# A change to a kernel

A Trainium2 kernel in raw Bass. Each change is traced through the code before it is run; then its result is given, and at the end why.

## The inputs

The reference program's inputs, by name, type and shape:

~~~text
x: float32 [8, 112, 256]
ctx_768: float32 [8, 375, 192]
mask_BxS2_bf1: bool [8, 375]
L0_attn_Wq: float32 [256, 512]
L0_attn_Wkv: float32 [256, 1024]
L0_attn_Wout: float32 [512, 256]
L0_attn_lambda_q1: float32 [32]
L0_attn_lambda_k1: float32 [32]
L0_attn_lambda_q2: float32 [32]
L0_attn_lambda_k2: float32 [32]
L0_attn_gamma: float32 [64]
L0_xattn_Wq: float32 [256, 256]
L0_xattn_bq: float32 [256]
L0_xattn_Wk: float32 [192, 256]
L0_xattn_bk: float32 [256]
L0_xattn_Wv: float32 [192, 256]
L0_xattn_bv: float32 [256]
L0_xattn_Wo: float32 [256, 256]
L0_xattn_bo: float32 [256]
L0_ffn_w_up: float32 [8, 1024, 256]
L0_ffn_w_down: float32 [8, 256, 1024]
L0_ffn_b_up: float32 [8, 1024]
L0_ffn_b_down: float32 [8, 256]
L0_ffn_w_router: float32 [8, 256]
L1_attn_Wq: float32 [256, 256]
L1_attn_bq: float32 [256]
L1_attn_Wk: float32 [256, 256]
L1_attn_bk: float32 [256]
L1_attn_Wv: float32 [256, 256]
L1_attn_bv: float32 [256]
L1_attn_Wo: float32 [256, 256]
L1_attn_bo: float32 [256]
L1_xattn_Wq: float32 [256, 256]
L1_xattn_Wk: float32 [192, 256]
L1_xattn_Wv: float32 [192, 256]
L1_xattn_Wo: float32 [256, 256]
L1_ffn_gate_w: float32 [256, 8]
L1_ffn_gate_b: float32 [8]
L1_ffn_w1: float32 [8, 256, 1024]
L1_ffn_b1: float32 [8, 1024]
L1_ffn_w2: float32 [8, 1024, 256]
L1_ffn_b2: float32 [8, 256]
L2_attn_Wq: float32 [256, 256]
L2_attn_bq: float32 [256]
L2_attn_Wk: float32 [256, 256]
L2_attn_bk: float32 [256]
L2_attn_Wv: float32 [256, 256]
L2_attn_bv: float32 [256]
L2_attn_Wo: float32 [256, 256]
L2_attn_bo: float32 [256]
L2_xattn_Wq: float32 [256, 256]
L2_xattn_bq: float32 [256]
L2_xattn_Wk: float32 [192, 256]
L2_xattn_bk: float32 [256]
L2_xattn_Wv: float32 [192, 256]
L2_xattn_bv: float32 [256]
L2_xattn_Wo: float32 [256, 256]
L2_xattn_bo: float32 [256]
L2_xattn_ln_gamma: float32 [256]
L2_xattn_ln_beta: float32 [256]
L2_ffn_rhs: float32 [256, 256]
L3_attn_w_qkv: float32 [768, 256]
L3_attn_w_out: float32 [256, 256]
L3_attn_b_out: float32 [256]
L3_attn_random_features: float32 [64, 16]
L3_xattn_Wq: float32 [256, 256]
L3_xattn_bq: float32 [256]
L3_xattn_Wk: float32 [192, 256]
L3_xattn_bk: float32 [256]
L3_xattn_Wv: float32 [192, 256]
L3_xattn_bv: float32 [256]
L3_xattn_W1: float32 [256, 512]
L3_xattn_b1: float32 [512]
L3_xattn_W2: float32 [512, 256]
L3_xattn_b2: float32 [256]
L3_ffn_w1_w: float32 [1024, 256]
L3_ffn_w1_s: float32 [1024]
L3_ffn_w2_w: float32 [1024, 256]
L3_ffn_w2_s: float32 [1024]
L3_ffn_h1_w: float32 [1024, 1024]
L3_ffn_h1_s: float32 [1024]
L3_ffn_h2_w: float32 [1024, 1024]
L3_ffn_h2_s: float32 [1024]
L3_ffn_w3_w: float32 [256, 1024]
L3_ffn_w3_s: float32 [256]
~~~

## The kernel

This version passes the check below. Parts that the changes do not touch are left out, as marked.

~~~python
import math
from contextlib import ExitStack
import numpy as np
import concourse.bass as bass
from concourse import mybir
F32 = mybir.dt.float32
BF16 = mybir.dt.bfloat16
F32R = mybir.dt.float32r
U32 = mybir.dt.uint32
U8 = mybir.dt.uint8
ALU = mybir.AluOpType
# ... lines 12 to 18 stand in the diff
LN_EPS = 1e-5
# ... lines 20 to 26 left out
        self.name, self.ctx = name, False
# ... lines 28 to 30 left out
        self.at, n = {}, 0
        for key, width in cols:
# ... lines 33 to 38 left out
        self.ctx = True
# ... lines 40 to 48 left out
        self.at, n = {}, 0
        for key, width in cols:
# ... lines 51 to 55 left out
        self.name, self.ctx = name, False
# ... lines 57 to 59 left out
        self.at, n = {}, 0
        for key, width in cols:
# ... lines 62 to 66 left out
        self.name, self.ctx, self.rope = name, False, rope
# ... lines 68 to 71 left out
        self.at, n = {}, 0
        for key, width in cols:
# ... lines 74 to 86 left out
SUBS = [
    Diff("L0_attn"),
    Cross("L0_xattn", clip=True),
    Ffn("L0_ffn", dn=8),
    Turned("L1_attn", rope=True),
    Cross("L1_xattn", mask=True),
# ... lines 93 to 103 left out
    _s.index = _i
# ... lines 105 to 110 left out
SLOT_COLS = [max(a.cols for a in ATTNS if a.slot == s) for s in range(2)]
RSLOTS, RCOLS = 4, 2048
# ... lines 113 to 124 left out
    for key, width in parts:
# ... lines 126 to 135 left out
        self.eng, self.sem, self.base, self.length, self.n = eng, sem, base, length, 0
# ... lines 137 to 141 left out
def decoder(nc, ctxT, mask, x, consts, ffn_small, packs, ring_dram, moe_up, moe_dn, out):
    ctx = ExitStack()
    with ctx:
        def sb(name, shape, dt=F32):
            return ctx.enter_context(nc.sbuf_tensor(name, shape, dt))
        def sem(name):
            return ctx.enter_context(nc.semaphore(name))
        cst = sb("cst", [128, CONST_COLS])
        ffs = sb("ffs", [128, FFN_COLS])
        wat = [sb(f"wat{s}", [128, SLOT_COLS[s]]) for s in range(2)]
# ... lines 152 to 162 left out
        def carve(arena, name):
            at = [0]
            def take(rows, *dims):
                n = int(np.prod(dims))
                a = arena[0:rows, at[0]:at[0] + n]
                at[0] += n
                assert at[0] <= arena.shape[1], (name, at[0])
                if len(dims) == 1:
                    return a
                names = "abcd"[:len(dims)]
                sizes = {k: v for k, v in zip(names, dims)}
# ... lines 174 to 180 stand in the diff
        rv = sb("rv", [T, 2, HEADS])
        lamt = sb("lamt", [T, 40])
        c_lo = sb("c_lo", [T, 2, HEADS])
        with ExitStack() as turn:
            def shared(name, shape, dt=F32):
                return turn.enter_context(nc.sbuf_tensor(name, shape, dt))
            mlpw = shared("mlpw", [128, 2, RCOLS])
            big = shared("big", [128, 14336])
            arena = shared("arena", [128, 12950])
            take = carve(big, "big cross")
# ... lines 191 to 199 stand in the diff
            n_sq = take(T, DM)
            n_rk = take(KT, 2, 2, 3)
# ... lines 202 to 233 left out
            d_v = take(T, 2, 8, 65)
            d_r = take(T, 8, 2)
            d_t = take(T, 2, 8, 64)
            d_on = take(T, 8, 64)
# ... lines 238 to 243 stand in the diff
            top = take(T, B, 8)
# ... lines 245 to 262 left out
        with ExitStack() as turn:
            def shared(name, shape, dt=F32):
                return turn.enter_context(nc.sbuf_tensor(name, shape, dt))
# ... lines 266 to 276 left out
        with ExitStack() as turn:
            def shared(name, shape, dt=F32):
# ... lines 279 to 293 stand in the diff
            diag = take(128, 2, 128)
            rsb = take(T, DM)
# ... lines 296 to 301 stand in the diff
            a, n = CONST_AT[key]
            return cst[0:rows, a:a + n]
        def f(key, rows=128):
            a, n = FFN_AT[key]
            return ffs[0:rows, a:a + n]
        def w(sub, key, rows=128):
            a, n = sub.at[key]
            return wat[sub.slot][0:rows, a:a + n]
# ... lines 310 to 313 left out
        land_in = [sem(f"land_in{i}") for i in range(2)]
        first_in = sem("first_in")
        ctx_in = [sem("ctx_in0"), sem("ctx_in1")]
        out_done = sem("out_done")
        passed = {e.engine: sem(f"passed_{n}") for n, e in (("sp", nc.sync), ("dve", nc.vector), ("pool", nc.gpsimd))}
# ... lines 319 to 321 left out
        am_ready, at_ready, ap_done = sem("am_ready"), sem("at_ready"), sem("ap_done")
# ... lines 323 to 331 stand in the diff
        xln_ready, xres_done = sem("xln_ready"), sem("xres_done")
        xt_ready, xt_done = sem("xt_ready"), sem("xt_done")
        lam_step, lam_exp = sem("lam_step"), sem("lam_exp")
        v_zero = sem("v_zero")
# ... lines 336 to 342 stand in the diff
        xrow_in, wup_in, wdn_in = ([sem(f"{k}_in{i}") for i in range(3)] for k in ("xrow", "wup", "wdn"))
# ... lines 344 to 350 left out
        glu_done = sem("glu_done")
# ... lines 352 to 358 stand in the diff
        cv_ready, cv_done = sem("cv_ready"), sem("cv_done")
# ... lines 360 to 366 left out
        crow_ready, cclip_in = sem("crow_ready"), sem("cclip_in")
# ... lines 368 to 376 stand in the diff
# ... lines 377 to 390 left out
        def wait_weights(eng, sub):
            eng.wait_ge(weights_in[sub.slot], 16 * (sub.order // 2 + 1))
# ... lines 393 to 416 left out
        def _(sp):
            sp.dma_start(cst[:, :], consts).then_inc(consts_in, 16)
            sp.dma_start(x_res[:, :, :], x.rearrange("b t d -> t b d")).then_inc(x_in, 16)
# ... lines 420 to 426 stand in the diff
            def pieces(sub, first, items):
                sp.wait_ge(cpv_done, at(ATTNS[7], "c4", B - 1, GROUPS))
                for i, item in enumerate(items):
                    for half in range(2):
                        j = first + 2 * i + half
                        sp.wait_ge(w_split, START + j - 1)
                        sp.dma_start(landing[:, half, :], ring_dram[item, :, half * PIECE:(half + 1) * PIECE])\
                            .then_inc(land_in[half], 16)
            def expert_tiles(sub):
                n = sub.index // 3
                sp.wait_ge(table_ready, n + 1)
# ... lines 438 to 471 left out
                sp.wait_ge(sent, 16 * B * sum(PICKS[:n + 1]))
# ... lines 473 to 477 left out
                for i in range(count):
# ... lines 479 to 483 left out
# ... lines 484 to 489 stand in the diff
                        sp.wait_ge(cv_ready, at(sub, "c3", b - 2, 3))
                        apart(sp)
                    elif sub.index > 1:
                        sp.wait_ge(cv_ready, at(SUBS[sub.index - 3], "c3", B - 1, 3))
                    if sub.mask:
                        if not first:
# ... lines 496 to 505 stand in the diff
                    for j in range(4):
                        sp.dma_start(wat[0][:, j * PIECE:(j + 1) * PIECE], ring_dram[RING_GLU + j // 2, :, j % 2 * PIECE:(j % 2 + 1) * PIECE])\
# ... lines 508 to 512 left out
            def next_weights(sub):
                if sub.order + 2 < len(ATTNS):
                    sp.wait_ge(xt_ready, xt_at(sub, B - 1))
                    nxt = ATTNS[sub.order + 2]
                    sp.dma_start(wat[sub.slot][:, 0:nxt.cols], packs[nxt.order]).then_inc(weights_in[nxt.slot], 16)
# ... lines 518 to 534 left out
        def _(pe):
# ... lines 536 to 597 left out
            def diff(sub):
# ... lines 599 to 645 left out
# ... lines 646 to 652 stand in the diff
                            mm = pe.matmul(bank[h // 3][0:T, 65 * (s % 6):65 * (s % 6) + 65], a_pt[:, s % 4, s // 4, :], d_v[:, p, h, :],
# ... lines 654 to 656 left out
                def output_columns_d(b):
                    pe.wait_ge(dn_scaled, START + b + 1)
# ... lines 659 to 661 left out
                    mm.then_inc(dnT_ready, 1)
                def project_out(b):
                    pe.wait_ge(dnT_done, START + b + 1)
# ... lines 665 to 832 left out
            def linear(sub):
# ... lines 834 to 860 left out
                def keys_values(b, p):
                    pe.wait_ge(sv_done, at(sub, "s1", b, 1))
                    for i in range(4):
                        pe.wait_ge(ap_done, at(sub, "s4", b, i + 1))
                        for m in range(2):
                            r = 4 * m + i
                            mm = pe.matmul(bank[5][:, 64 * r:64 * r + 64], l_e[0:T, i, 2 * T + 128 * m:2 * T + 128 * m + 128],
# ... lines 868 to 874 stand in the diff
                    for g in range(4):
                        for half in range(2):
                            r = 2 * g + half
# ... lines 878 to 881 left out
                pe.wait_ge(dn_done, START + SUBS[sub.index - 1].base["dn"] + B)
# ... lines 883 to 931 left out
            def cross(sub):
# ... lines 933 to 941 stand in the diff
                    for m in range(2):
                        for k in range(2):
                            mm = pe.matmul(out[:, m * T:(m + 1) * T], wq[:, k, 128 * m:128 * m + 128],
                                           xT[:, k, bass.ds(b * T, T)], start=(k == 0), stop=(k == 1))
                    mm.then_inc(cq_ready, 1)
# ... lines 947 to 960 stand in the diff
# ... lines 961 to 1012 left out
# ... lines 1013 to 1018 stand in the diff
# ... lines 1019 to 1040 left out
                def step(b, g, p, back, more, one, two):
# ... lines 1042 to 1154 left out
                    if routing and isinstance(b, int) and b >= B - 2:
# ... lines 1156 to 1164 stand in the diff
                    for k in range(2):
                        mm = pe.matmul(bank[4][0:T, 0:DM], xTb[:, p, k, :], wq[:, k, :], start=(k == 0), stop=(k == 1))
# ... lines 1167 to 1171 left out
                    mm.then_inc(cq_ready, 1)
# ... lines 1173 to 1181 stand in the diff
                    for t in range(3):
                        for m in range(2):
                            mm = pe.matmul(out[0:KT, 64 * t:64 * t + 64], n_ksq[:, m, t * KT:(t + 1) * KT], c("ones")[:, 0:64],
# ... lines 1185 to 1193 stand in the diff
                        pe.wait_ge(cqm_ready, at(sub, "c1", b, 1))
# ... lines 1195 to 1204 left out
                def values(b, p):
                    pe.wait_ge(cot_in, at(sub, "t1", b, 0))
                    pe.wait_ge(v_zero, 2)
                    pe.wait_ge(cv_done, at(sub, "c3", b, 3))
                    pe.wait_ge(nexp_done, START + 12 * b + 12)
                    for i in range(4):
                        for t in range(3):
                            for j in range(4):
                                h = head_in(i, j)
                                mm = pe.matmul(OT[32 * j:32 * j + 32, i * T:(i + 1) * T], vbuf[:, p, t, 32 * h:32 * h + 32],
# ... lines 1215 to 1220 stand in the diff
                keys(0, 0, 1, bank[5])
# ... lines 1222 to 1352 left out
            def quantised(sub):
                pe.wait_ge(xt_done, xt_at(SUBS[sub.index - 1], B - 1))
                pe.wait_ge(rq_step, 9)
                for m in range(2):
                    pe.matmul(bank[1][0:T, 128 * m:128 * m + 128], c("ones"), diag[:, m, :], start=True, stop=True)
# ... lines 1358 to 1365 stand in the diff
                        warm(OT, 256)
# ... lines 1367 to 1460 left out
        def _(act):
            for s, n in ((dk_done, 0), (dsq_ready, 0), (dnT_done, 0), (lsq_ready, 0), (ln_root_done, 0), (sv_done, 0), (ap_done, 0), (lkv_low, 0), (xt_done, 0), (up_done, 0),
                         (q_done, 0), (cq_done, 0), (ck_done, 0), (cv_done, 0), (cexp_done, 0), (ct0_done, 0),
                         (chid_done, 0), (nexp_done, 0)):
                act.sem_inc(s, START)
# ... lines 1466 to 1469 left out
            def value_rows(sub, b, p):
                act.wait_ge(v_zero, 2)
# ... lines 1472 to 1474 left out
            def queries_keys(sub, b, p, func):
                act.wait_ge(sp_ready, at(sub, "s1", b, 1))
                for s, key in enumerate(("bq", "bk")):
                    for m in range(2):
# ... lines 1479 to 1484 stand in the diff
                    nc.scalar.copy(d_x[:, p, 0, :, :], bank[4][:, 0:4 * T].rearrange("p (c n) -> p c n", c=4)).then_inc(sp_done, 1)
                def keys(b, p):
                    act.wait_ge(dk_ready, START + b + 1)
                    nc.scalar.copy(d_x[:, p, 1, :, :], bank[5][:, 0:4 * T].rearrange("p (c n) -> p c n", c=4)).then_inc(dk_done, 1)
                def value_rows(b, p):
                    act.wait_ge(sv_ready, at(sub, "s1", b, 1))
                    nc.scalar.copy(d_v[:, p, :, 0:64], OT[0:T, :].rearrange("p (h e) -> p h e", h=8)).then_inc(sv_done, 1)
# ... lines 1492 to 1506 left out
                def step(b, g, p, back, more, one, two):
# ... lines 1508 to 1517 left out
                    if back[0]:
# ... lines 1519 to 1524 stand in the diff
                queries_keys(sub, 0, 0, ACT.Exp)
                value_rows(sub, 0, 0)
                def step(b, g, p, back, more, one, two):
                    if more:
                        queries_keys(sub, b + 1, 1 - p, ACT.Exp)
# ... lines 1530 to 1535 stand in the diff
# ... lines 1536 to 1543 left out
                def step(b, g, p, back, more, one, two):
# ... lines 1545 to 1548 left out
                    if two:
# ... lines 1550 to 1555 stand in the diff
                    act.wait_ge(sp_done, at(sub, "s1", b, 1))
                    nc.scalar.activation(l_sq.rearrange("p (s m n) -> p s m n", s=2, m=2), l_x[:, :, :, 0:T], ACT.Square)\
# ... lines 1558 to 1564 left out
                def exps(b, groups):
                    for i in groups:
# ... lines 1567 to 1578 stand in the diff
                lengths(0)
                table_of(ACT.Exp)
                def step(b, g, p, back, more, one, two):
# ... lines 1582 to 1591 left out
                    if more:
                        table_of(ACT.Sqrt)
# ... lines 1594 to 1599 stand in the diff
# ... lines 1600 to 1740 left out
            def new_rows(sub):
# ... lines 1742 to 1750 stand in the diff
# ... lines 1751 to 1791 left out
        def _(dve):
# ... lines 1793 to 1829 left out
            def residual(sub, b, p):
                dve.wait_ge(cxb_ready, at(sub, "y1", b, 1))
# ... lines 1832 to 1837 stand in the diff
# ... lines 1838 to 1846 left out
                def values_in(b):
                    parts = [(k, slice(3 * k, min(3 * k + 3, 8)), min(3, 8 - 3 * k)) for k in range(3)]
# ... lines 1849 to 1879 left out
                def step(b, g, p, back, more, one, two):
# ... lines 1881 to 1889 left out
                    if two:
                        stats(sub, b - 2, p, 0)
# ... lines 1892 to 1897 stand in the diff
# ... lines 1898 to 1906 left out
                def step(b, g, p, back, more, one, two):
# ... lines 1908 to 1919 left out
                    if back[0]:
# ... lines 1921 to 1926 stand in the diff
# ... lines 1927 to 1953 left out
                def step(b, g, p, back, more, one, two):
# ... lines 1955 to 1972 left out
                    if one:
# ... lines 1974 to 1983 stand in the diff
# ... lines 1984 to 1989 left out
                def step(b, g, p, back, more, one, two):
# ... lines 1991 to 2000 left out
                    if one:
# ... lines 2002 to 2007 stand in the diff
# ... lines 2008 to 2016 left out
                def key_sums(b, p):
                    dve.wait_ge(nk_summed, START + b + 1)
                    dve.tensor_scalar(n_rk[:, p, 0, :], bank[4][0:KT, 0:192].rearrange("p (t e) -> p t e", e=64)[:, :, 0], 1e-24, None, ALU.max).then_inc(nk_ready, 1)
# ... lines 2020 to 2057 left out
            def split(high, low, src, high_done, count, done):
                dve.tensor_copy(high, src).then_inc(high_done, 1)
                dve.wait_ge(high_done, count)
                dve.tensor_tensor(low, src, high.bitcast(F32), ALU.subtract).then_inc(done, 1)
            def split_weights(j, k):
                half, pair = k % 2, k // 2 % 2
                cols = slice(half * PIECE, (half + 1) * PIECE)
                src = landing[:, half, :]
                if j < 4:
# ... lines 2067 to 2073 stand in the diff
                return a.unsqueeze(2).to_broadcast([T, rows.stop - rows.start, k])
            def route_read(n, c):
# ... lines 2076 to 2085 left out
                dve.sem_inc(route_in, 1)
# ... lines 2087 to 2377 left out
            def quantised(sub):
# ... lines 2379 to 2388 left out
                    ins = dve.tensor_scalar(rqf[:, m, :], rT_[:, m, :], qs[:, m, 5:6], MAGIC, ALU.mult, ALU.add)
# ... lines 2390 to 2396 stand in the diff
                    def quantise(k, p):
# ... lines 2398 to 2506 left out
        def _(pool):
            for s in (d_pool, am_ready, acos_done, sx_ready, ln_pool, xres_done, cqm_ready, cxb_ready, clo_ready, cclip_done, nk_squared,
                      nk_root):
                pool.sem_inc(s, START)
# ... lines 2511 to 2517 stand in the diff
# ... lines 2518 to 2531 left out
            def rows_for(sub, b, p):
# ... lines 2533 to 2535 left out
                nc.gpsimd.tensor_copy(xTb[:, p, :, :], xT[:, :, bass.ds(b * T, T)]).then_inc(sx_ready, 1)
# ... lines 2537 to 2541 left out
            def diff(sub):
                def root(b):
# ... lines 2544 to 2546 left out
# ... lines 2547 to 2553 stand in the diff
# ... lines 2554 to 2610 left out
            def linear(sub):
                wait_weights(pool, sub)
# ... lines 2613 to 2619 stand in the diff
# ... lines 2620 to 2627 left out
            def send_rows(n, t0, t1):
                c = next(i for i, run in enumerate(CHUNKS) if run[0] <= t0 < run[1])
                pool.wait_ge(clear_done, 16 * (REGIONS // 8))
                pool.wait_ge(slot_ready, len(CHUNKS) * n + c + 1)
                wait_xres(pool, SUBS[3 * n + 2], t1 - 1)
# ... lines 2633 to 2775 left out
def _columns_of(vector, rows=128):
    return np.ascontiguousarray(vector.reshape(-1, rows).T)
def _chunks(weight, rows=128):
    k, n = weight.shape[0] // rows, weight.shape[1]
# ... lines 2780 to 2785 stand in the diff
def _pack(sub, parts):
    out = np.zeros((128, sub.cols), np.float32)
# ... lines 2788 to 2795 left out
    for key, a in parts.items():
        at, n = sub.at[key]
# ... lines 2798 to 2815 left out
def kernel(**inputs):
# ... lines 2817 to 2820 left out
    for key, value in (("ident", np.eye(128)), ("iota", np.broadcast_to(np.arange(8), (128, 8))),
                       ("causal", np.tril(np.ones((128, 128)))[:, 0:T]), ("ones", np.ones((128, T))),
                       ("eps", np.full((128, 1), LN_EPS)), ("floor", np.full((128, 1), -CLAMP)),
                       ("minus_half", np.full((128, 8), -0.5)), ("plus_half", np.full((128, 8), 0.5)),
                       ("tile", np.broadcast_to(np.arange(max(TILES)), (128, max(TILES)))),
                       ("region", np.broadcast_to(np.arange(8) * REGION * ROWS - 1.0, (128, 8)))):
        at, n = CONST_AT[key]
# ... lines 2828 to 2830 left out
        at, n = FFN_AT[key]
# ... lines 2832 to 2837 left out
    put("rhsT", _chunks(a["L2_ffn_rhs"].T))
    for key, name in (("s1", "w1_s"), ("s2", "w2_s"), ("sh1", "h1_s"), ("sh2", "h2_s")):
# ... lines 2840 to 2847 stand in the diff
    cos, sin, rot = _rope_tables()
    rf, lengths, minus8 = np.zeros((128, 128), np.float32), np.zeros((128, 128), np.float32), np.zeros((128, 128), np.float32)
# ... lines 2850 to 2857 left out
    parts = {
        "L0_attn": {**qkv(s["L0_attn"], a["L0_attn_Wq"], w_kv[:, :512], w_kv[:, 512:]), "wo": _chunks(a["L0_attn_Wout"]),
                    "lam": np.concatenate([a["L0_attn_lambda_" + k] for k in ("q1", "k1", "q2", "k2")]),
                    "gamma": np.tile(a["L0_attn_gamma"], 2)[:, None]},
# ... lines 2862 to 2888 left out
    ring[RING_GLU], ring[RING_GLU + 1] = _chunks(a["L3_ffn_w1_w"].T), _chunks(a["L3_ffn_w2_w"].T)
    for j in range(4):
# ... lines 2891 to 2897 stand in the diff
    nc = bacc.Bacc("TRN2", target_bir_lowering=False, num_devices=1)
    dram = {k: nc.dram_tensor("in_" + k, v.shape, mybir.dt.from_np(v.dtype), kind="ExternalInput").ap()
# ... lines 2900 to 2905 left out
~~~

## The check

Each version is built for the chip and then run in the instruction-level simulator with its race detector on. The run must end, and the outputs must be finite and agree with the reference within bounds. A version can fail by a data race, a semaphore race, a deadlock, NaN or inf, wrong values, a read of memory that it has not written, or a refusal by the build. The simulator fills memory that was never written with NaN and refuses most reads of bytes that still belong to an earlier tile. The race detector takes semaphore waits and drains, with what follows from them, as order. Queue order serves between TensorE's matmuls and transposes, except in the row-tile case below; on another engine it does not order a compute instruction's write after an earlier compute instruction's read, whatever the distance. It also counts as data races, when nothing orders them, two engines on one PSUM bank and 32-partition quadrant, reads included; two matmuls from different row tiles of one tiling mode into one bank and quadrant; and two Pool instructions in which different Q7 cores both read or both write the same 16 partitions, the cores being counted from each operand's start partition. A wait on an engine's compute instruction covers its earlier compute instructions. Most reads of SBUF or PSUM bytes last written under another tensor's name are refused, padding included.

## Change 1, to the kernel above

~~~diff
--- before.py
+++ after.py
@@ -12,7 +12,7 @@
 ACT = mybir.ActivationFunctionType
 AX_X = mybir.AxisListType.X
 B, T, DM = 8, 112, 256
-S2, KC, KT = 375, 96, 125
+S2, S2P, KT = 375, 376, 125
 HEADS, GROUPS = 16, 4
 EXPERTS, HID, HALF = 8, 1024, 448
 START = 64
@@ -174,7 +174,7 @@
                 return a.rearrange(f"p ({' '.join(names)}) -> p {' '.join(names)}", **sizes)
             return take
         junk = sb("junk", [T, DM])
-        ctxb = sb("ctxb", [KC, 2, 2, S2])
+        ctxs = sb("ctxs", [128, 2, 3, S2P], F32R)
         maskb = sb("maskb", [T, 2, S2], U8)
         nm = sb("nm", [T, 2, HEADS])
         ls = sb("ls", [T, 2, HEADS])
@@ -191,9 +191,9 @@
             c_kT = take(128, 2, 2, S2)
             c_oT = take(128, 2, T)
             c_hT = take(128, 4, T)
-            c_row = take(T, 2, S2)
             c_pts = take(KT, 2, 3, 4 * T)
             c_sc = take(T, 2, 4, S2)
+            c_row = take(T, 2, S2)
             n_ksq = take(128, 2, S2)
             n_qp = take(T, 2, DM)
             n_qh = take(T, 2, DM)
@@ -238,6 +238,7 @@
             d_sq = take(T, 8, 64)
             d_rms = take(T, 5, 8)
             d_oT = take(128, 4, T)
+            raw = arena[:, 8480:8480 + 4 * S2P].rearrange("p (a c n) -> p a c n", a=2, c=2)
             take = carve(arena[:, 8480:], "routing beside a cross attention")
             xs = take(T, B, DM)
             lg = take(T, B, 8)
@@ -279,15 +280,20 @@
                 return turn.enter_context(nc.sbuf_tensor(name, shape, dt))
             layer = [[None, None], [None, None]]
             layer[0][0], layer[0][1], layer[1][0] = (shared(f"hid{k}", [128, 8, HALF], F32R) for k in range(3))
+            shared("spare0", [128, 1208])
+            slot_a = shared("slot_a", [128, 2, RCOLS], F32R)
             tmp = shared("tmp", [128, 4, HALF])
-            shared("spare0", [128, 256])
-            slot_a = shared("slot_a", [128, 2, RCOLS], F32R)
             layer[1][1] = shared("hid3", [128, 8, HALF], F32R)
             xsplit = shared("xsplit", [128, 2, 2, B * T], F32R)
-            scratch = shared("scratch", [128, 2836])
+            shared("spare1", [128, 1472])
             slot_b = shared("slot_b", [128, 2, RCOLS], F32R)
             hid = [[layer[a][to] for to in range(2)] for a in range(2)]
             wsplit = [slot_a[:, 0, :], slot_a[:, 1, :], slot_b[:, 0, :], slot_b[:, 1, :]]
+        with ExitStack() as turn:
+            def shared(name, shape, dt=F32):
+                return turn.enter_context(nc.sbuf_tensor(name, shape, dt))
+            shared("front0", [128, 8960])
+            scratch = shared("scratch", [128, 2836])
             take = carve(scratch, "quantised")
             qf = take(T, 2, DM)
             rqf = take(128, 2, DM)
@@ -296,6 +302,8 @@
             qs = take(128, 2, 8)
             qbT = take(128, 2 * T).bitcast(BF16).rearrange("p (a b c) -> p a b c", a=2, b=2)
             rqT = take(128, DM).bitcast(BF16).rearrange("p (a b) -> p a b", a=2)
+            shared("front1", [128, 16384 - 8960 - 2836])
+            kv = shared("kv", [128, 2, 4 * DM], F32R)
         bank = [ctx.enter_context(nc.psum_tensor(f"bank{i}", [128, 512], F32)) for i in range(8)]
         OT, TL = bank[6], bank[7]
         def c(key, rows=128):
@@ -323,9 +331,9 @@
         arot_ready, asin_done, acos_done, ar_done = sem("arot_ready"), sem("asin_done"), sem("acos_done"), sem("ar_done")
         as_ready, amax_done, anm_ready, anm_done = sem("as_ready"), sem("amax_done"), sem("anm_ready"), sem("anm_done")
         anm_clear = sem("anm_clear")
-        lkv_clear = sem("lkv_clear")
+        arena_set = sem("arena_set")
         dk_ready, dk_done, do_ready, do_in, d_step, d_pool = (sem(k) for k in ("dk_ready", "dk_done", "do_ready", "do_in", "d_step", "d_pool"))
-        dsq_ready, dn_scaled, dnT_ready, dnT_done, dv_ones = (sem(k) for k in ("dsq_ready", "dn_scaled", "dnT_ready", "dnT_done", "dv_ones"))
+        dsq_ready, dn_scaled, dnT_ready, dnT_done = (sem(k) for k in ("dsq_ready", "dn_scaled", "dnT_ready", "dnT_done"))
         lkv_ready, lkv_low, lkv_high, so_ready = sem("lkv_ready"), sem("lkv_low"), sem("lkv_high"), sem("so_ready")
         ln_dve, ln_pool = sem("ln_dve"), sem("ln_pool")
         ln_in = sem("ln_in")
@@ -336,7 +344,7 @@
         mix_step = sem("mix_step")
         rt_ready, rt_step, rt_exp = sem("rt_ready"), [sem("rt_step0"), sem("rt_step1")], sem("rt_exp")
         wt_T, wt_done = sem("wt_T"), sem("wt_done")
-        clear_ready, clear_done = sem("clear_ready"), sem("clear_done")
+        clear_done = sem("clear_done")
         ex_ready, route_in = sem("ex_ready"), sem("route_in")
         count_ready, slot_ready, table_ready, xs_ready = sem("count_ready"), sem("slot_ready"), sem("table_ready"), sem("xs_ready")
         sent = sem("sent")
@@ -352,7 +360,7 @@
         w_high, w_split = sem("w_high"), sem("w_split")
         h_high, h_split = sem("h_high"), sem("h_split")
         x_high, x_split = sem("x_high"), sem("x_split")
-        rq_step, rq_T, rq_done = sem("rq_step"), sem("rq_T"), sem("rq_done")
+        rq_step = sem("rq_step")
         q_step, q_T, q_done = sem("q_step"), sem("q_T"), sem("q_done")
         cq_ready, cq_done, cqm_ready = sem("cq_ready"), sem("cq_done"), sem("cqm_ready")
         ck_ready, ck_done = sem("ck_ready"), sem("ck_done")
@@ -368,9 +376,19 @@
         nx_ready, ns_ready, nexp_done, nv_done = sem("nx_ready"), sem("ns_ready"), sem("nexp_done"), sem("nv_done")
         nq_ready, nq_step, nq_root = sem("nq_ready"), sem("nq_step"), sem("nq_root")
         nk_squared, nk_summed, nk_ready, nk_root = sem("nk_squared"), sem("nk_summed"), sem("nk_ready"), sem("nk_root")
+        part_high, part_low, part_out = sem("part_high"), sem("part_low"), [sem("part_out0"), sem("part_out1")]
+        parts = nc.dram_tensor("parts", (B, 128, 3, S2P), F32, kind="Internal").ap()
         slots = nc.dram_tensor("slots", (REGIONS, ROWS, DM), F32, kind="Internal").ap()
         slot_rows = slots.rearrange("r p d -> (r p) d")
         block = ctx.enter_context(nc.Block())
+        def kv_weights(sub, key):
+            a = sub.at[key][0]
+            k = a - sub.at["wk"][0]
+            return [kv[:, i, k:k + 2 * DM].rearrange("p (c n) -> p c n", c=2) for i in range(2)]
+        def kv_products(weights, p):
+            high, low = weights
+            x = [ctxs[:, p, i, :] for i in range(3)]
+            return ((high[:, 0, :], x[0]), (low[:, 0, :], x[0]), (high[:, 0, :], x[2]), (high[:, 1, :], x[1]), (low[:, 1, :], x[1]))
         def tile_of(n, i):
             return sum(TILES[:n]) + i
         def at(sub, unit, b, k):
@@ -420,7 +438,7 @@
             sp.dma_start(wat[0][:, 0:ATTNS[0].cols], packs[0]).then_inc(weights_in[0], 16)
             sp.dma_start(wat[1][:, 0:ATTNS[1].cols], packs[1]).then_inc(weights_in[1], 16)
             sp.dma_start(ffs[:, :], ffn_small).then_inc(ffn_small_in, 16)
-            sp.wait_ge(clear_ready, 1)
+            sp.wait_ge(v_zero, 3)
             for i in range(REGIONS // 8):
                 sp.dma_start(slots[8 * i:8 * i + 8, :, :].rearrange("r p d -> (r p d)").rearrange("(p n) -> p n", p=128),
                              mlpw[:, 0, :]).then_inc(clear_done, 16)
@@ -484,6 +502,18 @@
                     if i + 3 < count:
                         down_weights(i + 3)
                 store(count - 1)
+            for done in part_out:
+                sp.sem_inc(done, START)
+            def split_contexts():
+                for i in range(B + 2):
+                    if i >= 2:
+                        sp.wait_ge(part_low, i - 1)
+                        sp.dma_start(parts[i % B, :, :, :], ctxs[:, i % 2, :, :].bitcast(F32)).then_inc(part_out[i % 2], 16)
+                    if i < B:
+                        sp.dma_start(raw[:, i % 2, :, :], ctxT[(i + 2) % B, :, :, :]).then_inc(land_in[i % 2], 16)
+                for p in range(2):
+                    sp.sem_inc(ctx_in[p], 16)
+                    sp.wait_ge(part_out[p], START + 8 * B)
             def cross_context(sub):
                 def load(b, p, first):
                     if not first:
@@ -496,10 +526,13 @@
                             sp.wait_ge(crow_ready, b - 1)
                             apart(sp)
                         sp.dma_start(maskb[:, p, :], mask[bass.ds(b, 1), :].to_broadcast([T, S2])).then_inc(mask_in[p], 16)
-                    sp.dma_start(ctxb[:, p, :, :], ctxT[bass.ds(b, 1), :, :, :].rearrange("o k c n -> (o k) c n"))\
+                    sp.dma_start(ctxs[:, p, :, :].bitcast(F32), parts[bass.ds(b, 1), :, :, :].rearrange("o k c n -> (o k) c n"))\
                         .then_inc(ctx_in[p], 16)
-                load(0, 0, True)
-                load(1, 1, True)
+                if sub.index == 1:
+                    split_contexts()
+                else:
+                    load(0, 0, True)
+                    load(1, 1, True)
                 next_weights(SUBS[sub.index - 1])
                 if sub.mlp:
                     sp.wait_ge(xt_ready, xt_at(SUBS[sub.index - 1], B - 1))
@@ -646,7 +679,7 @@
                 def values(b, p):
                     pe.wait_ge(ap_done, at(sub, "s4", b, 4))
                     pe.wait_ge(sv_done, at(sub, "s1", b, 1))
-                    pe.wait_ge(dv_ones, 1)
+                    pe.wait_ge(arena_set, 1)
                     for h in range(8):
                         for k in range(2):
                             s = 2 * h + k
@@ -868,7 +901,7 @@
                                            vbuf[0:T, p, 0, 64 * r:64 * r + 64], start=True, stop=True)
                     mm.then_inc(lkv_ready, 1)
                 def outputs(b):
-                    pe.wait_ge(lkv_clear, 1)
+                    pe.wait_ge(arena_set, 2)
                     pe.wait_ge(lkv_low, START + b + 1)
                     pe.wait_ge(lkv_high, START + b + 1)
                     pe.wait_ge(cot_in, at(sub, "t1", b, 0))
@@ -933,9 +966,7 @@
                 routing = SUBS[sub.index + 1] if sub.index in (1, 4) else None
                 nr = sub.index // 3
                 bank0_reads = 6 * nr
-                wq, wk, wv = (w(sub, "wq").rearrange("p (c n) -> p c n", c=2),
-                              w(sub, "wk", KC).rearrange("p (c n) -> p c n", c=2),
-                              w(sub, "wv", KC).rearrange("p (c n) -> p c n", c=2))
+                wq, wk, wv = w(sub, "wq").rearrange("p (c n) -> p c n", c=2), kv_weights(sub, "wk"), kv_weights(sub, "wv")
                 u = START + 3 * sub.base["ln"]
                 def q_in(b, p, out):
                     wait_rows(pe, sub, b)
@@ -947,14 +978,12 @@
                 def keys(b, p, m, out):
                     if m == 0:
                         ctx_wait(sub, b, p)
-                    for k in range(2):
-                        mm = pe.matmul(out[:, 0:S2], wk[:, k, 128 * m:128 * m + 128], ctxb[:, p, k, :],
-                                       start=(k == 0), stop=(k == 1))
+                    for k, (wx, x) in enumerate(kv_products(wk, p)):
+                        mm = pe.matmul(out[:, 0:S2P], wx[:, 128 * m:128 * m + 128], x, start=(k == 0), stop=(k == 4))
                     mm.then_inc(ck_ready, 1)
                 def value_rows(b, p, t, out):
-                    for k in range(2):
-                        mm = pe.matmul(out[0:KT, 0:DM], ctxb[:, p, k, t * KT:(t + 1) * KT], wv[:, k, :],
-                                       start=(k == 0), stop=(k == 1))
+                    for k, (wx, x) in enumerate(kv_products(wv, p)):
+                        mm = pe.matmul(out[0:KT, 0:DM], x[:, t * KT:(t + 1) * KT], wx, start=(k == 0), stop=(k == 4))
                     mm.then_inc(cv_ready, 1)
                 def scores(b, g, p):
                     if g == 0:
@@ -1013,6 +1042,7 @@
                 def y_taken(b):
                     pe.wait_ge(ln_dve, u + 3 * b + 1)
                 wait_weights(pe, sub)
+                pe.wait_ge(part_low, B + 1 + sub.index // 3)
                 if sub.mlp:
                     pe.wait_ge(mlp_in, 32)
                 keys(0, 0, 0, bank[4])
@@ -1156,9 +1186,7 @@
                         route(b, g)
                 cross_steps(pe, step, 8 if sub.mlp else 7)
             def cross_normed(sub):
-                wq, wk, wv = (w(sub, "wq").rearrange("p (c n) -> p c n", c=2),
-                              w(sub, "wk", KC).rearrange("p (c n) -> p c n", c=2),
-                              w(sub, "wv", KC).rearrange("p (c n) -> p c n", c=2))
+                wq, wk, wv = w(sub, "wq").rearrange("p (c n) -> p c n", c=2), kv_weights(sub, "wk"), kv_weights(sub, "wv")
                 u = START + 3 * sub.base["ln"]
                 def query_rows(b, p):
                     pe.wait_ge(nx_ready, b + 1)
@@ -1173,9 +1201,8 @@
                 def keys(b, p, m, out):
                     if m == 0:
                         ctx_wait(sub, b, p)
-                    for k in range(2):
-                        mm = pe.matmul(out[:, 0:S2], wk[:, k, 128 * m:128 * m + 128], ctxb[:, p, k, :],
-                                       start=(k == 0), stop=(k == 1))
+                    for k, (wx, x) in enumerate(kv_products(wk, p)):
+                        mm = pe.matmul(out[:, 0:S2P], wx[:, 128 * m:128 * m + 128], x, start=(k == 0), stop=(k == 4))
                     mm.then_inc(ck_ready, 1)
                 def key_sums(b, out):
                     pe.wait_ge(nk_squared, START + 2 * b + 2)
@@ -1185,9 +1212,8 @@
                                            start=(m == 0), stop=(m == 1))
                     mm.then_inc(nk_summed, 1)
                 def value_rows(b, p, t, out):
-                    for k in range(2):
-                        mm = pe.matmul(out[0:KT, 0:DM], ctxb[:, p, k, t * KT:(t + 1) * KT], wv[:, k, :],
-                                       start=(k == 0), stop=(k == 1))
+                    for k, (wx, x) in enumerate(kv_products(wv, p)):
+                        mm = pe.matmul(out[0:KT, 0:DM], x[:, t * KT:(t + 1) * KT], wx, start=(k == 0), stop=(k == 4))
                     mm.then_inc(cv_ready, 1)
                 def scores_t(b, t, p):
                     if t == 0:
@@ -1215,6 +1241,7 @@
                                                n_pts[:, p, t, i, j * T:(j + 1) * T], start=(t == 0), stop=(t == 2))
                     mm.then_inc(nv_done, 1)
                 wait_weights(pe, sub)
+                pe.wait_ge(part_low, B + 1 + sub.index // 3)
                 keys(0, 0, 0, TL)
                 query_rows(0, 0)
                 wait_rows(pe, sub, B - 1)
@@ -1358,8 +1385,8 @@
                     for k in range(2):
                         mm = pe.transpose(bank[0][:, 256 * k + 128 * m:256 * k + 128 * m + 128],
                                           rqf[:, m, 128 * k:128 * k + 128], ident)
-                mm.then_inc(rq_T, 1)
-                pe.wait_ge(rq_done, 2)
+                mm.then_inc(wt_T, 1)
+                pe.wait_ge(wt_done, 4)
                 with pe.Fori(0, B // 2) as pair:
                     b0 = pair * 2
                     for _ in range(4):
@@ -1479,6 +1506,14 @@
                         ins = nc.scalar.activation(a_x[:, p, 2 * s + m, :], bank[4][:, (2 * s + m) * T:(2 * s + m + 1) * T], func,
                                                    bias=w(sub, key)[:, m:m + 1])
                 ins.then_inc(sp_done, 1)
+            def split_context(b, p):
+                act.wait_ge(land_in[p], 8 * (b - p) + 16)
+                act.wait_ge(part_out[p], START + 8 * (b - p))
+                nc.scalar.copy(ctxs[:, p, 0:2, :], raw[:, p, :, :]).then_inc(part_high, 1)
+            def split_kv(sub):
+                wait_weights(act, sub)
+                a = sub.at["wk"][0]
+                nc.scalar.copy(kv[:, 0, :], wat[1][:, a:a + 4 * DM]).then_inc(part_high, 1)
             def diff(sub):
                 def queries(b, p):
                     act.wait_ge(sp_ready, at(sub, "s1", b, 1))
@@ -1519,6 +1554,10 @@
                         squares(b)
                     if more:
                         value_rows(b + 1, 1 - p)
+                    if back[0]:
+                        split_context(b, p)
+                    if isinstance(b, int) and b == B - 2:
+                        split_kv(SUBS[sub.index + 1])
                 cross_steps(act, step, 2, per=1)
             def causal(sub):
                 wait_weights(act, sub)
@@ -1530,6 +1569,8 @@
                         value_rows(sub, b + 1, 1 - p)
                     if two:
                         rows_in(B + sub.base["row"], b - 2, bank[5])
+                    if isinstance(b, int) and b == B - 2:
+                        split_kv(SUBS[sub.index + 1])
                 cross_steps(act, step, 2, per=1)
             def rope(sub):
                 def exps(b):
@@ -1550,6 +1591,8 @@
                         rows_in(B + sub.base["row"], b - 2, bank[5])
                     if more and not isinstance(b, int) or isinstance(b, int) and b + 2 < B:
                         queries_keys(sub, b + 2, p, ACT.Identity)
+                    if isinstance(b, int) and b == B - 2:
+                        split_kv(SUBS[sub.index + 1])
                 cross_steps(act, step, 2, per=1)
             def linear(sub):
                 def squares(b):
@@ -1567,12 +1610,12 @@
                         act.wait_ge(at_ready, at(sub, "s4", b, i + 1))
                         nc.scalar.activation(l_e[:, i, :], bank[i][:, 0:2 * T + 256], ACT.Exp, scale=0.125).then_inc(ap_done, 1)
                 def keys_values(b):
-                    act.wait_ge(lkv_clear, 1)
+                    act.wait_ge(arena_set, 2)
                     act.wait_ge(lkv_ready, START + b + 1)
                     nc.scalar.copy(l_kv[0:64, :, 0:32], bank[5][0:64, :].rearrange("p (r n) -> p r n", r=8)[:, :, 0:32])\
                         .then_inc(lkv_low, 1)
                 wait_weights(act, sub)
-                act.wait_ge(lkv_clear, 1)
+                act.wait_ge(arena_set, 2)
                 squares(0)
                 value_rows(sub, 0, 0)
                 table_of(ACT.Sqrt)
@@ -1594,6 +1637,8 @@
                         lengths(b + 1)
                         value_rows(sub, b + 1, 1 - p)
                         table_of(ACT.Exp)
+                    if isinstance(b, int) and b == B - 2:
+                        split_kv(SUBS[sub.index + 1])
                 cross_steps(act, step, 2, per=1)
             def route_exps(n, c):
                 rows = slice(*CHUNKS[c]) if n else slice(0, B)
@@ -1742,9 +1787,9 @@
                 for b in range(B):
                     rows_in(B + sub.base["row"], b, bank[b % 2])
             def quantised(sub):
-                act.wait_ge(rq_T, 1)
-                nc.scalar.copy(rqT[:, :, :], bank[0][:, 0:512].rearrange("p (k n) -> p k n", k=2)).then_inc(rq_done, 1)
-                nc.scalar.copy(rsb[:, :], bank[1][0:T, 0:DM]).then_inc(rq_done, 1)
+                act.wait_ge(wt_T, 3)
+                nc.scalar.copy(rqT[:, :, :], bank[0][:, 0:512].rearrange("p (k n) -> p k n", k=2)).then_inc(wt_done, 1)
+                nc.scalar.copy(rsb[:, :], bank[1][0:T, 0:DM]).then_inc(wt_done, 1)
                 with act.Fori(0, B // 2) as pair:
                     b0 = pair * 2
                     for p in range(2):
@@ -1832,6 +1877,15 @@
                 apart(dve)
                 dve.wait_ge(cy_ready, at(sub, "y1", b, 1))
                 dve.tensor_tensor(res[:, p, :], TL[0:T, DM:2 * DM], xb[:, p, :], ALU.add).then_inc(ln_dve, 1)
+            def split_context(b, p):
+                dve.wait_ge(part_high, b + 1)
+                dve.tensor_tensor(ctxs[:, p, 2, :], raw[:, p, 0, :], ctxs[:, p, 0, :].bitcast(F32), ALU.subtract)
+                dve.tensor_tensor(ctxs[64:128, p, 1, :], raw[64:128, p, 1, :], ctxs[64:128, p, 1, :].bitcast(F32), ALU.subtract)\
+                    .then_inc(part_low, 1)
+            def split_kv(sub):
+                dve.wait_ge(part_high, B + 1 + sub.index // 3)
+                a = sub.at["wk"][0]
+                dve.tensor_tensor(kv[:, 1, :], wat[1][:, a:a + 4 * DM], kv[:, 0, :].bitcast(F32), ALU.subtract).then_inc(part_low, 1)
             def diff(sub):
                 def maxima(b):
                     for i in range(4):
@@ -1892,6 +1946,10 @@
                         rows_out(sub, b - 2, p)
                     if back[0]:
                         values_in(b)
+                    if back[0]:
+                        split_context(b, p)
+                    if isinstance(b, int) and b == B - 2:
+                        split_kv(SUBS[sub.index + 1])
                 cross_steps(dve, step, 2, per=1)
             def causal(sub):
                 tri = w(sub, "tri", T).unsqueeze(1).to_broadcast([T, 4, T])
@@ -1921,6 +1979,8 @@
                         output_in(sub, b, so_ready, at(sub, "o1", b, 1))
                     if one:
                         output_columns(sub, b - 1)
+                    if isinstance(b, int) and b == B - 2:
+                        split_kv(SUBS[sub.index + 1])
                 cross_steps(dve, step, 2, per=1)
             def rope(sub):
                 cos, sin = (w(sub, key).unsqueeze(1).to_broadcast([128, 4, T]) for key in ("cos", "sin"))
@@ -1974,10 +2034,12 @@
                         output_columns(sub, b - 1)
                     if two:
                         rows_out(sub, b - 2, p)
+                    if isinstance(b, int) and b == B - 2:
+                        split_kv(SUBS[sub.index + 1])
                 cross_steps(dve, step, 2, per=1)
             def linear(sub):
                 def queries_keys(b):
-                    dve.wait_ge(lkv_clear, 1)
+                    dve.wait_ge(arena_set, 2)
                     dve.wait_ge(sp_ready, at(sub, "s1", b, 1))
                     dve.tensor_copy(l_x[:, :, :, 0:T], bank[4][:, 0:4 * T].rearrange("p (s m n) -> p s m n", s=2, m=2))\
                         .then_inc(sp_done, 1)
@@ -2002,6 +2064,8 @@
                         output_columns(sub, b - 1)
                     if back[0]:
                         output_in(sub, b, so_ready, at(sub, "o1", b, 1))
+                    if isinstance(b, int) and b == B - 2:
+                        split_kv(SUBS[sub.index + 1])
                 cross_steps(dve, step, 2, per=1)
             def cross_normed(sub):
                 def query_rows(b, p):
@@ -2067,7 +2131,7 @@
                     dve.wait_ge(first_in, 64)
                     src = wat[0][:, j * PIECE:(j + 1) * PIECE]
                 else:
-                    dve.wait_ge(land_in[half], 8 * (j - 4 - half) + 16)
+                    dve.wait_ge(land_in[half], 8 * B + 8 * (j - 4 - half) + 16)
                 split(wsplit[2 * pair][:, cols], wsplit[2 * pair + 1][:, cols], src, w_high, j + 1, w_split)
             route_step = [Steps(dve, rt_step[n], 0, 120) for n in range(2)]
             def spread_over(a, rows, k=8):
@@ -2390,7 +2454,7 @@
                 step(ins)
                 step(dve.tensor_scalar(rqf[:, :, :], rqf[:, :, :], -MAGIC, None, ALU.add))
                 step(dve.tensor_scalar(rqf[:, :, :], rqf[:, :, :], 127.0, -127.0, ALU.min, ALU.max))
-                dve.wait_ge(rq_done, 2)
+                dve.wait_ge(wt_done, 4)
                 with dve.Fori(0, B // 2) as pair:
                     b0 = pair * 2
                     row = [x_res[:, bass.ds(b0 + p, 1), :].rearrange("p o n -> p (o n)") for p in range(2)]
@@ -2511,7 +2575,7 @@
             nc.gpsimd.memset(vbuf, 0.0).then_inc(v_zero, 1)
             pool.wait_ge(v_zero, 1)
             nc.gpsimd.memset(vspace[0:KT, :].rearrange("p (s e) -> p s e", e=32)[:, :, 16:17], 1.0).then_inc(v_zero, 1)
-            nc.gpsimd.memset(mlpw[:, 0, :], 0.0).then_inc(clear_ready, 1)
+            nc.gpsimd.memset(mlpw[:, 0, :], 0.0).then_inc(v_zero, 1)
             pool.wait_ge(consts_in, 16)
             def ln_root(sub, b, p, unit):
                 u = sub.base["ln"] + int(sub.per["ln"]) * b + unit
@@ -2547,7 +2611,7 @@
                     pool.wait_ge(d_pool, START + 2 * b + 1)
                     nc.gpsimd.tensor_tensor(d_rms[:, 2, :], d_rms[:, 1, :], c("plus_half", T), ALU.pow).then_inc(d_pool, 1)
                 wait_weights(pool, sub)
-                nc.gpsimd.memset(d_v[:, :, :, 64:65], 1.0).then_inc(dv_ones, 1)
+                nc.gpsimd.memset(d_v[:, :, :, 64:65], 1.0).then_inc(arena_set, 1)
                 rows_for(sub, 0, 0)
                 def step(b, g, p, back, more, one, two):
                     if one:
@@ -2613,7 +2677,7 @@
                 wait_rows(pool, sub, B - 1)
                 nc.gpsimd.memset(l_kv, 0.0)
                 nc.gpsimd.memset(l_one, 1.0)
-                nc.gpsimd.memset(l_x, 0.0).then_inc(lkv_clear, 1)
+                nc.gpsimd.memset(l_x, 0.0).then_inc(arena_set, 1)
                 rows_for(sub, 0, 0)
                 def step(b, g, p, back, more, one, two):
                     if two:
@@ -2780,6 +2844,8 @@
     out = np.zeros((128, k * n), np.float32)
     out[:rows] = weight.reshape(k, rows, n).transpose(1, 0, 2).reshape(rows, k * n)
     return out
+def _folded(weight):
+    return np.concatenate([weight[0:128], np.concatenate([weight[128:], weight[128:]])], axis=1)
 def _by_group(weight, head=head_of):
     order = [head(g, j) for g in range(GROUPS) for j in range(4)]
     return weight.reshape(HEADS, -1)[order].reshape(weight.shape)
@@ -2840,8 +2906,8 @@
         put(key, _columns_of(a["L3_ffn_" + name]))
     put("s3row", np.broadcast_to(a["L3_ffn_w3_s"], (128, DM)))
     def qkv(sub, wq, wk, wv):
-        rows = KC if sub.ctx else 128
-        return {"wq": _chunks(wq), "wk": _chunks(wk, rows), "wv": _chunks(wv, rows)}
+        rows = _folded if sub.ctx else _chunks
+        return {"wq": _chunks(wq), "wk": rows(wk), "wv": rows(wv)}
     def biases(name, head):
         return {"bq": _columns_of(a[name + "_bq"]), "bk": _columns_of(a[name + "_bk"]),
                 "bvT": _columns_of(_by_group(a[name + "_bv"], head))}
@@ -2891,7 +2957,7 @@
         ring[RING_H1 + j] = _chunks(a["L3_ffn_h1_w"].T[:, 256 * j:256 * j + 256])
         ring[RING_H2 + j] = _chunks(a["L3_ffn_h2_w"].T[:, 256 * j:256 * j + 256])
     ring[RING_W3] = _chunks(a["L3_ffn_w3_w"].T)
-    arrays = {"ctxT": np.ascontiguousarray(a["ctx_768"].reshape(B, S2, 2, KC).transpose(0, 3, 2, 1)),
+    arrays = {"ctxT": np.stack([_folded(np.pad(x.T, ((0, 0), (0, S2P - S2)))) for x in a["ctx_768"].reshape(B, S2, 192)]).reshape(B, 128, 2, S2P),
               "mask": a["mask_BxS2_bf1"], "x": a["x"], "consts": consts, "ffn_small": ffn_small, "ring": ring,
               "moe_up": moe_up, "moe_dn": moe_dn}
     arrays.update({f"pack{i}": p for i, p in enumerate(packs)})
~~~

### Trace

1. The hunks in order.
- Constants: KC goes, S2P=376 arrives.
- `ctxb` becomes `ctxs` [128,2,3,376] F32R. `c_row` moves behind `c_sc`. `raw` is carved at arena column 8480.
- `slot_a`, `tmp`, `scratch` and `slot_b` move, and `kv` [128,2,1024] F32R is new.
- `lkv_clear` and `dv_ones` merge into `arena_set`, `clear_ready` into `v_zero`, `rq_T`/`rq_done` into `wt_T`/`wt_done`.
- New: `part_high`, `part_low`, `part_out[2]`, DRAM `parts`, `kv_weights`, `kv_products`.
- SP: `split_contexts`, loads from `parts`. PE: five products per key or value tile, plus a wait on `part_low`.
- ACT and DVE: `split_context` and `split_kv` in the attention steps. Host: `_folded`.
- `land_in` waits for the weight pieces rise by 8*B.

2. Space. `ctxb` took 1500 columns and `ctxs` takes 2256, so 3024 B more per partition. The first overlay is 4096+14336+12950=31382 columns. The new weight overlay is 10752+1208+4096+1792+3584+3584+1472+4096=30584, so it stays below. The front overlay is 8960+2836+4588+2048=18432, exactly the end of `big`. The total of the rest cannot be formed.

3. Do `c_row` and `kv` collide? From 4096: `c_kT` 1500, `c_oT` 224, `c_hT` 448, `c_pts` 2688, `c_sc` 3000 end at 11956, and `c_row` ends at 12706. `kv` is 16384 to 18432. `slot_a` starts at 11960 and ends at 16056, below `kv`. `slot_a` overlaps `c_row`, which matters only if the last cross attention uses `c_row`. Those lines are left out. `tmp` (16056 to 17848) lies over `kv`, and its writes are left out too.

4. Arithmetic. `_folded` gives chunk 0 = rows 0..127 and chunk 1 = rows 128..191 twice. `ctxs[:,p,0:2]` takes the rounded copy, index 2 the low part of chunk 0, and rows 64..127 of index 1 become the low part of chunk 1. The products are high0·x0, low0·x0, high0·x2, high1·x1, low1·x1: correct, low·low of chunk 0 dropped. The in-place subtract has both inputs starting at partition 64, one quadrant. All 376 columns come from host-padded data, so the pad is written under `ctxs`.

5. SP's trips in `split_contexts`. i=0,1 load contexts 2 and 3 into `raw`. i=2 waits `part_low`>=1, stores `parts[2]`, reloads slot 0. i=7 waits 6, stores `parts[7]` and loads context (7+2)%8=1. i=8 waits 7 and stores `parts[0]`. i=9 waits 8 and stores `parts[1]`. Each `part_out` gets 4*16=64, so START+8*B=128 is exact. Each `land_in` also gets 64, matching the new 8*B offset. SP therefore assumes that `part_low` value k means context split k-1 is done, for all k up to 8.

6. ACT's own waits. `split_context(7,1)` waits `land_in[1]`>=8*6+16=64, the i=7 load, and `part_out[1]`>=START+48, the stores of i=3,5,7. Both need only `part_low`>=6, which split 5 gives. That closes for SP's part.

7. Does `split_kv` keep those counts? It is called under `isinstance(b, int) and b == B - 2`, that is in step 6. In `diff`, both ACT and DVE call `split_context(b, p)` under `back[0]` with the current b. Step 6 thus runs context split 6 and then `split_kv(SUBS[1])`, and context split 7 comes only in step 7. On ACT the increments are: splits 0..6 bring `part_high` to 7, the weight copy brings it to 8, split 7 brings it to 9.

8. DVE at step 6: `split_context(6)` waits `part_high`>=7, passes, and leaves `part_low`=7. Then `split_kv` does `dve.wait_ge(part_high, B + 1 + sub.index // 3)` with index 1: 8+1+0=9. ACT has reached only 8 by its step 6. The ninth increment is ACT's `split_context(7,1)`. DVE stands at the end of its step 6 until then.

9. Can ACT reach split 7 while DVE stands? In ACT's step, `squares(b)` under `back[0]` precedes `split_context(b, p)`. So at b=7 it squares the normalised attention output of batch 7. DVE produces the input in `values_in(b)`, called in its step 7 under `back[0]`, behind the blocked `split_kv`. The body of `squares` is left out, but it squares data of batch b, and `values_in(b)` is DVE's taking of that batch's values from PSUM. The cycle is: DVE step 6 waits for ACT split 7, ACT split 7 stands behind `squares(7)`, `squares(7)` needs DVE step 7. Both queues are strict FIFO by the Trainium skill's "TensorE: Matmul & The Clock Gate", so nothing overtakes.

10. If ACT did get through, `part_low` would go to 8 by the weight split. SP's i=9 wait for 8 would then store `parts[1]` with context split 7's low part not yet ordered. The numbering is inconsistent either way.

11. The other attentions. For index 4, 7 and 10 the values are 10, 11 and 12, with no context splits in between. ACT's copy and DVE's wait then agree, so only `diff` is at odds.

12. Merged semaphores. `arena_set` is raised by Pool twice, with waits of 1 in diff and 2 in linear. `v_zero`>=3 covers the `mlpw` memset. `wt_T`>=3 and `wt_done`>=4 need two of each from the routing, whose lines are left out.

13. Weighing. Layout overlaps and the `wt_done` count stay open on unseen lines. The count in step 8 is firm: DVE asks for nine `part_high` in step 6 when only eight can precede it. The ninth sits behind work that needs DVE's next step. This comes in the first attention, on every schedule, before any cross attention reads `kv`. The forecast is a deadlock, with a data race on context 1 as the lesser possibility.

Verdict before the run: it deadlocks (chance of passing: 12 in 100).

### Result

The version deadlocked.

~~~text
DeadlockException: Deadlock detected!
simulate(): machine quiescent with 13 timeline(s) still parked — deadlock:
  Core 0: DVE waits for ACT, ACT waits for PE, PE waits for DVE.
  The program has branches, so an instruction said to be still to come may never run.
  Core 0: DVE is stuck at I-17399 (TensorTensor, kernel.py:1888): part_high (Sem252) is 8 and must be >= 9. ACT I-13553 (TensorCopy, kernel.py:1512) would add 1, but comes 8 instructions after I-13538, where ACT is stuck; 3 more instructions would add to it.
  Core 0: ACT is stuck at I-13538 (Activation, kernel.py:1530): at_ready (Sem126) is 92 and must be >= 93. PE I-2520 (Matmult, kernel.py:676) would add 1, but co
~~~

## Trying a fix

Step 8 found it: in `diff`, DVE's `split_kv` asks `part_high` for 9 at 8; step 9's cycle holds ACT, with `at_ready` at 92, before context split 7. The weight split has to follow that split in both queues, which also cures step 10's numbering.

~~~diff
--- before.py
+++ after.py
@@ -1557,5 +1557,5 @@
                     if back[0]:
                         split_context(b, p)
-                    if isinstance(b, int) and b == B - 2:
+                    if isinstance(b, int) and b == B - 1:
                         split_kv(SUBS[sub.index + 1])
                 cross_steps(act, step, 2, per=1)
@@ -1949,5 +1949,5 @@
                     if back[0]:
                         split_context(b, p)
-                    if isinstance(b, int) and b == B - 2:
+                    if isinstance(b, int) and b == B - 1:
                         split_kv(SUBS[sub.index + 1])
                 cross_steps(dve, step, 2, per=1)
~~~

Context splits now bring `part_high` and `part_low` to 8 and the weight split brings them to 9, which fits the waits of DVE, SP and PE. `values_in(7)` precedes DVE's wait for 9. The patch needs step 7 with an integer `b`, likely because step 6 has one. The later attentions keep their counts. Overlays in left-out lines and the merged `wt_done` counts could still hide a second fault, so passing is likely but not sure. Chance of passing: 70 in 100.

The patched version read memory that it had not written, or went out of bounds.

~~~text
RuntimeError: Attempt to read data for sbuf tensor kv (id: 50) accessed memory that's potentially conflicting with
  - arena (line 186, 
~~~

### A second try, on top of the first

The deadlock is gone, and a layout fault that it hid now shows. The message says a read of `kv` met bytes that may belong to `arena`; it is cut after `line 186`. Step 2's plain column sum ends `kv` at 18432, where `arena` begins, with no room to spare. The likely cause is padding of each tensor to 32 bytes. `scratch` takes 2836 columns, 11344 bytes, and pads to 11360; the change's `front1` takes 4588, 18352 bytes, and pads to 18368. That moves `kv` by 8 columns, so the end of its low half lies under the first 8 of `arena`. The other printed spacers are whole multiples. The repair makes both sizes whole, with `kv` starting at 16384: 8960 + 2848 + 4576. Moving `arena` would shift more.

~~~diff
--- before.py
+++ after.py
@@ -294,5 +294,5 @@
                 return turn.enter_context(nc.sbuf_tensor(name, shape, dt))
             shared("front0", [128, 8960])
-            scratch = shared("scratch", [128, 2836])
+            scratch = shared("scratch", [128, 2848])
             take = carve(scratch, "quantised")
             qf = take(T, 2, DM)
@@ -303,5 +303,5 @@
             qbT = take(128, 2 * T).bitcast(BF16).rearrange("p (a b c) -> p a b c", a=2, b=2)
             rqT = take(128, DM).bitcast(BF16).rearrange("p (a b) -> p a b", a=2)
-            shared("front1", [128, 16384 - 8960 - 2836])
+            shared("front1", [128, 16384 - 8960 - 2848])
             kv = shared("kv", [128, 2, 4 * DM], F32R)
         bank = [ctx.enter_context(nc.psum_tensor(f"bank{i}", [128, 512], F32)) for i in range(8)]
~~~

2848 and 4576 columns are 11392 and 18304 bytes, multiples of 128, so padding to 32, 64 or 128 bytes adds nothing and `kv` ends exactly at `arena`. No total grows, since the front overlay stays below the first one's 31382 columns, and the carve inside `scratch` is unchanged. The risk is in what runs after the first read of `kv`: the parts of `big` in left-out lines, the `wt_done` counts and the numeric bounds. Chance of passing: 74 in 100.

The patched version passed the check.

The run confirms that both patches together pass; the version was not run on a chip. They cure both faults, leaving the change and its wait counts whole. The weight split gives up its place in step 6. "step 9's cycle holds ACT, with `at_ready` at 92" joins two accounts: step 9 named `squares(7)`. An integer `b` in step 7 rested on left-out `cross_steps`, and the 32-byte unit remains inferred. Neither resized line was tested alone.

## Why change 1 failed

The first rule comes from the code and the message: a wait must not ask for an increment that stands behind work needing what the waiter does only after that wait. `part_high` and its waits are new in the change. The second comes from the second message and the inferred padding: an overlay sized to the column has to count the padding. The old weight overlay, which held `scratch`, summed to 30996 columns and left 386 before the end of the first overlay.

For the first fault a chip would hang too: the Trainium skill's "Debugging Trainium Hangs" names unsatisfiable semaphore waits as a cause, and ACT and DVE queues are strict FIFO.

The trace in hindsight. Step 8 decided the deadlock, and the first message confirms its numbers.

Step 9 does not name the cycle that the run reports. `squares(b)` does stand before `split_context(b, p)` in ACT's step, but the message holds ACT 8 instructions before that split's copy, at an activation waiting for a PE matmul, and the reported cycle is DVE, ACT, PE. The link from `squares(7)` to DVE's step 7 rested on the unprinted body of `squares`, and the run does not test it.

Step 2 is where the second fault slipped through: it ends the front overlay "exactly the end of `big`" by adding columns without padding. Step 3 repeats it: with the inferred padding, `kv` lay at 16392 to 18440, not at 16384 to 18432.

Step 10's second fault, a store of `parts[1]` at `part_low` 8 before the low part of context split 7, is absent in the patched version, where the eighth `part_low` increment is that split's.

Step 11's counts 10, 11 and 12 hold. The doubts of steps 3 and 12 rested on left-out lines; the patched version leaves those lines alone and passes.

To carry over. When a shared counter covers a loop's increments plus one extra, and the extra step is placed inside the loop, count the producer's increments at that very trip and check that the missing one does not stand behind work that needs what the waiting engine does only after the wait. When an overlay is sized to end where another tensor begins, or close before it, add up padded sizes, not columns.
